# A change to a kernel

A Trainium2 kernel in raw Bass. Each change is traced through the code before it is run; then its result is given, and at the end why.

## The inputs

The reference program's inputs, by name, type and shape:

~~~text
x: float32 [1250, 512]
src: int32 [40000]
dst: int32 [40000]
L0_gnn_w_self: float32 [512, 512]
L0_gnn_w_neigh: float32 [512, 512]
L0_gnn_bias: float32 [512]
L0_gnn_gamma: float32 [512]
L0_gnn_beta: float32 [512]
L0_mix_w_qkv: float32 [512, 1536]
L0_mix_proj_mat: float32 [8, 64, 64]
L0_mix_w_proj: float32 [512, 512]
L0_mix_b_proj: float32 [512]
L0_ffn_ln_scale: float32 [512]
L0_ffn_ln_bias: float32 [512]
L0_ffn_shared_in_w: float32 [2048, 512]
L0_ffn_shared_out_w: float32 [512, 1024]
L0_ffn_shared_out_b: float32 [512]
L0_ffn_expert_in_w: float32 [2048, 512]
L0_ffn_expert_out_weight: float32 [8, 512, 1024]
L0_ffn_expert_out_bias: float32 [8, 512]
L0_ffn_group_gate_w: float32 [2, 512]
L0_ffn_expert_gate_w: float32 [8, 512]
L0_ffn_group_bias: float32 [2]
L0_ffn_expert_bias: float32 [8]
~~~

## The kernel

This version passes the check below. Parts that the changes do not touch are left out, as marked.

~~~python
from contextlib import ExitStack
import numpy as np
import concourse.bass as bass
from concourse import mybir
F32 = mybir.dt.float32
F16 = mybir.dt.float16
I32 = mybir.dt.int32
ALU = mybir.AluOpType
ACT = mybir.ActivationFunctionType
AX = mybir.AxisListType
NODES = 1250
EDGES = 40000
DIM = 512
HEADS = 8
HD = DIM // HEADS
HID = 1024
EXP = 8
EPG = 4
P = 125
TILES = NODES // P
C = DIM // 128
J = HID // 128
PAIRS = HEADS // 2
ETILES = EDGES // P
BLK = 114
NBLK = -(-NODES // BLK)
CHUNK = 32
HALF = NODES // 2
PACK = 4096
WID = -(-HALF // 4) * 4
DEG = WID
HB = WID // 2 + 2
GRP = 4
RING = 4
DVE_DST = (3, 7)
ACT_DST = tuple(n for n in range(CHUNK // GRP) if n not in DVE_DST)
CGRP = CHUNK // GRP
# ... lines 38 to 40 left out
WS = 256.0
HS = 16.0
NSLOT = 8
NSTG = 2
GROUPS = [(0, 4), (4, 4), (8, 2)]
# ... lines 46 to 50 left out
ST = 128
NT = (TOPK * NODES - EXP) // ST + EXP
NG = NT + 1
# ... lines 54 to 63 left out
def build(nc, a, out):
    with ExitStack() as ctx:
# ... lines 66 to 69 left out
        PS = ctx.enter_context(nc.psum_tensor("banks", [128, 8, 512], F32))
        ps = [PS[:, i, :] for i in range(8)]
        x = sb("x", [P, TILES, DIM])
        xnf = sb("xn", [128, TILES, DIM])
        xn = xnf[0:P]
        xT = sb("xT", [128, 2, C, NODES], F16)
        nacc, nagg = 2 * NBLK * DIM, 2 * C * NBLK * BLK
        big = sb("big", [128, nacc + nagg], F16)
        W = sb("W", [128, NSLOT, 2, 2048], F16)
# ... lines 79 to 81 left out
        scr = big[:, nacc:nacc + nagg].bitcast(F32)
        aggT = big[:, nacc:nacc + nagg].rearrange("p (s c n) -> p s c n", s=2, c=C)
        hT = big[:, 0:2 * J * NODES].rearrange("p (s j n) -> p s j n", s=2, j=J)
        wqk = stg[:, :, :].rearrange("p u n -> p (u n)").rearrange("p (k n) -> p k n", k=8)
        Wqp = W[:, NSLOT - 2:NSLOT, :, :].rearrange("p k s (c n) -> p s k c n", c=C)
        mscr = xnf[:, :, :].rearrange("p t d -> p (t d)")
        kph = mscr[0:P, 2048:3072].rearrange("p (b n) -> p b n", b=2)
        stv = mscr[0:P, 3072:3072 + 2 * PAIRS * 129].rearrange("p (b n) -> p b n", b=2)
# ... lines 90 to 92 left out
        xflat = xT[:, :, :, :].rearrange("p s c n -> p (s c n)")
# ... lines 94 to 96 left out
        def scr_v(t):
            return stv[:, t % 2, :].rearrange("p (r n) -> p r n", r=PAIRS)
        def attn(t):
            return mscr[0:P, 512 * (t % 2):512 * (t % 2) + 512].rearrange("p (z n) -> p z n", z=2)
        def attT(t):
            return mscr[:, 1024 + 1000 * (t % 2):2024 + 1000 * (t % 2)].bitcast(F16)[:, 0:2 * C * P].rearrange(
                "p (s c n) -> p s c n", s=2, c=C)
        ident = sb("ident", [128, 128])
# ... lines 105 to 111 stand in the diff
        rows = sb("rows", [1, 2, DIM])
        ob = sb("ob", [9, DIM])
        lnsb = sb("lnsb", [128, 2, C])
        gw = sb("gw", [128, C, 10])
        gws = sb("gws", [128, C, 2, 10], F16)
# ... lines 117 to 119 left out
        rs = sb("rs", [P, 8, TILES])
        L = sb("L", [P, TILES, 10])
        gt = sb("gt", [P, 16, TILES, EPG])
        ident16 = sb("ident16", [128, 128], F16)
# ... lines 124 to 148 left out
        ohs = [b[:, 0:GRP * 2 * HB].rearrange("p (k n) -> p k n", k=GRP) for b in ring]
# ... lines 150 to 152 left out
        xs = W[0:P, 1:4, :, :].rearrange("p u s n -> p (u s n)")[:, 0:2 * TILES * DIM].rearrange("p (s t n) -> p s t n", s=2, t=TILES)
# ... lines 154 to 173 left out
        S = {n: sem(n) for n in names}
# ... lines 175 to 179 left out
        turned = [PS[:, 2 * z:2 * z + 2, :].rearrange("p b (j n) -> p (b j) n", n=ST) for z in range(2)]
# ... lines 181 to 183 left out
        def _(sp):
            sp.dma_start(scr[0:80, 3940:4440].bitcast(I32), a["dst"].rearrange("(p n) -> p n", p=80)).then_inc(S["ld_edges"], 16)
# ... lines 186 to 190 left out
            sp.dma_start(wqk, a["wqkT"]).then_inc(S["ld_wqk"], 16)
            sp.wait_ge(S["pool_bd"], 1)
            for h in range(HEADS):
                r, o = h // 2, HD * (h % 2)
                sp.dma_start(projbd[o:o + HD, r, o:o + HD], a["proj_mat"][h]).then_inc(S["ld_bd"], 16)
            sp.dma_start(rows[0:1, 0, :], a["gnn_bias"]).then_inc(S["ld_small"], 16)
            sp.dma_start(rows[0:1, 1, :], a["b_proj"]).then_inc(S["ld_small"], 16)
            sp.dma_start(ob[:, :], a["ob"]).then_inc(S["ld_small"], 16)
            sp.dma_start(lnsb[:, :, :], a["lnsb"]).then_inc(S["ld_small"], 16)
            sp.dma_start(gw[:, :, :], a["gate"]).then_inc(S["ld_small"], 16)
            sp.dma_start(gam[:, :], a["gamma"].to_broadcast([P, DIM])).then_inc(S["ld_small"], 16)
            sp.dma_start(bet[:, :], a["beta"].to_broadcast([P, DIM])).then_inc(S["ld_small"], 16)
            sp.dma_start(gbias[:, :], a["gbias"].to_broadcast([P, 10])).then_inc(S["ld_small"], 16)
            sp.wait_ge(S["wp_mm"], 8)
# ... lines 205 to 214 left out
        def _(pool):
            n_ch = [0]
            def link(ins):
                n_ch[0] += 1
                ins.then_inc(S["pool_ch"], 1)
                pool.wait_ge(S["pool_ch"], n_ch[0])
            g = nc.gpsimd
            g.iota(scr[0:P, 0:WID].bitcast(I32), pattern=[[1, WID]], base=0, channel_multiplier=0).then_inc(S["iota_rdy"], 1)
            g.iota(scr[0:P, 1024:1024 + NBLK + 1].bitcast(I32), pattern=[[BLK, NBLK + 1]], base=0, channel_multiplier=0).then_inc(S["iota_rdy"], 1)
            g.iota(scr[0:80, 1040:1044].bitcast(I32), pattern=[[1, 4]], base=0, channel_multiplier=4).then_inc(S["iota_rdy"], 1)
            g.iota(scr[0:16, 1048:1049].bitcast(I32), pattern=[[1, 1]], base=0, channel_multiplier=1).then_inc(S["iota_rdy"], 1)
# ... lines 226 to 229 left out
            g.affine_select(out=ident[:, :], in_=ident[:, :], compare_op=ALU.not_equal, fill=1.0, base=0,
                            pattern=[[-1, 128]], channel_multiplier=1).then_inc(S["pool_const"], 1)
            g.affine_select(out=tri[:, :], in_=tri[:, :], compare_op=ALU.is_ge, fill=1.0, base=0,
                            pattern=[[-1, 128]], channel_multiplier=1).then_inc(S["pool_const"], 1)
            g.memset(projbd[:, :, :], 0.0).then_inc(S["pool_bd"], 1)
            g.memset(kvbd[:, :, :], 0.0).then_inc(S["pool_const"], 1)
            g.memset(aggacc[0:BLK], 0.0).then_inc(S["agg_add"], 1)
            g.memset(cntacc[:, :], 0.0).then_inc(S["deg_add"], 1)
            g.memset(dstT[:, ETILES:], -4096.0).then_inc(S["pool_const"], 1)
            g.memset(srcT[:, ETILES:], 0.0).then_inc(S["pool_const"], 1)
            g.memset(srcv[:, ETILES:], 0.0).then_inc(S["pool_const"], 1)
            g.iota(tokid[:, :], pattern=[[P, TILES]], base=0, channel_multiplier=1).then_inc(S["tok_zero"], 1)
            g.memset(zero_i[:, :], 0).then_inc(S["tok_zero"], 1)
            for t in range(TILES):
                pool.wait_ge(S["xs_h"], t + 1)
                g.tensor_tensor(xs[:, 1, t, :], xn[:, t, :], xs[:, 0, t, :], ALU.subtract).then_inc(S["xs_l"], 1)
            for t in range(TILES):
                for u in range(2):
                    n = 2 * t + u
                    pool.wait_ge(S["eh_h"], n + 1)
                    g.tensor_tensor(hrow[t % 2][:, HID + 512 * u:HID + 512 * (u + 1)], mscr[0:P, 1024 + 512 * u:1536 + 512 * u],
                                    hrow[t % 2][:, 512 * u:512 * (u + 1)], ALU.subtract).then_inc(S["eh_l"], 1)
# ... lines 252 to 259 left out
            def gathered(i):
                pool.wait_ge(g_in[i % 2], 16 * (i // 2 + 1))
                pool.nop().then_inc(S["g_rdy"], 1)
            n = 0
            for t0, nt in GROUPS:
                c0, w = t0 * P, nt * P
                for j in range(J):
                    pool.wait_ge(S["h_h"], n + 1)
                    g.tensor_tensor(hT[:, 1, j, c0:c0 + w], mscr[:, 1024 + 512 * (n % 2):1024 + 512 * (n % 2) + w],
                                    hT[:, 0, j, c0:c0 + w], ALU.subtract).then_inc(S["h_rdy"], 1)
# ... lines 270 to 284 left out
            for i in range(1, NG):
                if i + 1 < NG:
                    pool.wait_ge(S["turned"], i)
                    gather(i + 1)
                gathered(i)
            pool.nop().then_inc(S["g_rdy"], 1)
            pool.wait_ge(S["y_st"], 16 * (NT + 3))
            for t in range(TILES):
                for k in range(TOPK):
# ... lines 294 to 296 left out
                    g.indirect_dma_start(yg[n % 4], None, y_rows, bass.IndirectOffsetOnAxis(ap=sloti[:, 0, k, t:t + 1], axis=0)
                                         ).then_inc(yg_in[n % 4], 16)
        @block.scalar
        def _(act):
            s = nc.scalar
            def unit(u):
                act.wait_ge(stg_in[u % NSTG], 16 * (u // NSTG + 1))
                what = unit_needs(u)
                if what and what[0] == "expert":
                    act.wait_ge(S["me_mm"], ends[what[1]] + 1)
                elif what:
                    act.wait_ge(S[what[0]], what[1])
                s.activation(W[:, u % NSLOT, 0, :], stg[:, u % NSTG, :], ACT.Copy, scale=WS).then_inc(S["w_h"], 1)
            sq = [0]
            def sqrts(t0, nt):
                sq[0] += 1
# ... lines 313 to 332 stand in the diff
                k0 = act.value_load(tab[0:1, bass.ds(i, 1)], min_val=0, max_val=ETILES)
                b = act.value_load(tab[0:1, bass.ds(i + MAXCH, 1)], min_val=0, max_val=NBLK - 1)
                s.activation(iotaB[0], iotaD[:, :], ACT.Identity, bias=bbase[:, bass.ds(b, 1)]).then_inc(S["iota_b"], 1)
                act.wait_ge(S["iota_b"], i + 1)
                return k0
            def group(i, k0, n):
                act.wait_ge(S["oh_used"], i * CGRP + (n + 1))
                for k in range(GRP):
                    s.activation(dist[ACT_DST.index(n) % 2][:, k, :], iotaB[0], ACT.Abs, scale=-1.0, bias=dstT[:, bass.ds(k0 + (n * GRP + k), 1)]).then_inc(S["oh_dist"], 1)
                act.wait_ge(S["oh_dist"], (i * len(ACT_DST) + (ACT_DST.index(n) + 1)) * GRP)
                s.activation(ohd[n % RING], dist[ACT_DST.index(n) % 2], ACT.Relu, scale=-1.0, bias=one[0:P, 0:1]).then_inc(S["oh_d"], 1)
            def digits(i):
                act.wait_ge(S["dec_a"], 2 * i + 2)
                s.activation(Ccnt[:, 1, :], Ccnt[:, 1, :], ACT.Copy, scale=1.0 / PACK, bias=-ROUND).then_inc(S["dec_b"], 1)
            def counts_T(i, q):
                n = GROUPS[q][1]
# ... lines 349 to 369 stand in the diff
                chunk(2 * p + 3, 2 * p + 2)
            chunk(2 * npair + 2, 2 * npair + 1)
            digits(2 * npair + 2)
            for q in range(3):
                counts_T(2 * npair + 2, q)
            unit(U_V)
            def means_T(b):
                act.wait_ge(S["aT_mm"], b + 1)
                s.activation(aggT[:, 0, :, b * BLK:(b + 1) * BLK], ps[6 + b % 2][:, 0:C * BLK].rearrange("p (c n) -> p c n", c=C),
                             ACT.Copy).then_inc(S["aT_h"], 1)
            for t in range(TILES):
# ... lines 381 to 384 left out
                s.activation(mscr[0:P, o:o + 512], ps[2 * (t % 2)][0:P, :], ACT.Relu, scale=-1 / WS).then_inc(S["k_neg"], 1)
                s.activation(mscr[0:P, o + 512:o + 1024], ps[2 * (t % 2)][0:P, :], ACT.Relu, scale=1 / WS).then_inc(S["k_rel"], 1)
                act.wait_ge(S["k_neg"], t + 1)
                s.activation(mscr[0:P, o:o + 512], mscr[0:P, o:o + 512], ACT.Exp, scale=-1.0).then_inc(S["k_exp"], 1)
                if t >= 2:
                    act.wait_ge(S["kvacc_mm"], t - 1)
                s.activation(scr_v(t)[:, :, 0:128], ps[2 * (t % 2) + 1][0:P, :].rearrange("p (r n) -> p r n", r=PAIRS),
                             ACT.Copy, scale=1 / WS).then_inc(S["v_ev"], 1)
# ... lines 393 to 397 left out
            for r in range(PAIRS):
                for t0, nt in GROUPS:
# ... lines 400 to 405 left out
                    s.activation(mscr[:, o:o + w], ps[n % 4][:, 0:w], ACT.Relu, scale=-1 / WS).then_inc(S["q_neg"], 1)
                    s.activation(mscr[:, o + 512:o + 512 + w], ps[n % 4][:, 0:w], ACT.Relu, scale=1 / WS).then_inc(S["q_rel"], 1)
                    act.wait_ge(S["q_neg"], n + 1)
                    s.activation(mscr[:, o:o + w], mscr[:, o:o + w], ACT.Exp, scale=-1.0).then_inc(S["q_exp"], 1)
                    n += 1
            for t in range(TILES):
# ... lines 412 to 414 left out
                s.activation(attT(t)[:, 0], ps[6 + t % 2][:, 0:C * P].rearrange("p (c n) -> p c n", c=C), ACT.Copy).then_inc(S["tT_h"], 1)
                if 2 <= t <= 4:
                    unit(NSLOT - 4 + t)
            def gnn_out(t):
                act.wait_ge(S["gn_mm"], t + 1)
                s.copy(xn[:, t, :], ps[t % 4][0:P, :]).then_inc(S["gn_cp"], 1)
            def yT_high(n):
# ... lines 422 to 429 left out
                s.activation(xT[:, 0, c, t0 * P:t0 * P + w], ysc[:, o:o + w], ACT.Copy).then_inc(S["yT_h"], 1)
            def hid_e(t, us=(0, 1)):
                for u in us:
# ... lines 433 to 436 left out
                    s.activation(mscr[0:P, 512 * u:512 * (u + 1)], ps[2 * u][0:P, :], ACT.Silu, scale=1 / WS).then_inc(S["eh_silu"], 1)
# ... lines 438 to 440 left out
                    s.activation(hrow[t % 2][:, 512 * u:512 * (u + 1)], mscr[0:P, 1024 + 512 * u:1536 + 512 * u],
                                 ACT.Copy).then_inc(S["eh_h"], 1)
            act.wait_ge(S["tok_zero"], 2)
            act.dma_start(tok_of.rearrange("(p i) o -> p (i o)", p=128), zero_i[:, :]).then_inc(S["y_st"], 16)
            act.wait_ge(S["ld_small"], 16 * 8)
# ... lines 446 to 488 left out
            for t0, nt in GROUPS:
                w = nt * P
                for j in range(J):
# ... lines 492 to 494 left out
                    s.activation(mscr[:, 512 * (n % 2):512 * (n % 2) + w], ps[2 * (n % 2)][:, 0:w], ACT.Silu,
                                 scale=1 / WS).then_inc(S["h_silu"], 1)
                    act.wait_ge(S["h_f"], n + 1)
                    s.activation(hT[:, 0, j, t0 * P:t0 * P + w], mscr[:, 1024 + 512 * (n % 2):1024 + 512 * (n % 2) + w],
                                 ACT.Copy).then_inc(S["h_h"], 1)
# ... lines 500 to 504 left out
            ends, total = starts, starts[EXP - 1]
            def high(i):
                act.wait_ge(S["turned"], i + 1)
                s.activation(hgT[:, bass.ds(i % 2, 1), 0].rearrange("p z j n -> p (z j) n"), turned[0], ACT.Copy).then_inc(S["hg_h"], 1)
            def result(i):
                act.wait_ge(S["me_mm"], i + 1)
                act.wait_ge(S["y_st"], 16 * i + 16)
                s.activation(yb, ps[4][:, :], ACT.Copy).then_inc(S["y_cp"], 1)
                act.wait_ge(S["y_cp"], i + 1)
                act.dma_start(y_rows[bass.ds(i * ST, ST), :], yb).then_inc(S["y_st"], 16)
            act.wait_ge(S["turned"], 1)
            s.activation(hgT[:, 0, 0], turned[0], ACT.Copy).then_inc(S["hg_h"], 1)
# ... lines 517 to 525 left out
            with act.Fori(total + 1, NT + 2) as i:
                act.dma_start(y_rows[bass.ds(i * ST, ST), :], yb).then_inc(S["y_st"], 16)
        @block.vector
        def _(dve):
# ... lines 530 to 532 left out
            def link(ins):
                n_ch[0] += 1
                ins.then_inc(S["dve_ch"], 1)
                dve.wait_ge(S["dve_ch"], n_ch[0])
            def unit(u):
                dve.wait_ge(S["w_h"], u + 1)
                v.scalar_tensor_tensor(out=W[:, u % NSLOT, 1, :], in0=stg[:, u % NSTG, :], scalar=WS,
                                       in1=W[:, u % NSLOT, 0, :], op0=ALU.mult, op1=ALU.subtract).then_inc(S["w_rdy"], 1)
# ... lines 541 to 551 left out
            def stats(src, t0, nt, ready=None):
                for t in range(t0, t0 + nt):
                    if ready is not None:
# ... lines 555 to 560 left out
            def norm(g):
                t0, nt = GROUPS[g]
# ... lines 563 to 565 left out
                for t in range(t0, t0 + nt):
                    v.tensor_scalar(xn[:, t, :], x[:, t, :], mv[:, t, 0:1], rs[:, 5, t:t + 1], ALU.subtract,
                                    ALU.mult).then_inc(S["xn_rdy"], 1)
            def xT_low(t):
# ... lines 570 to 575 stand in the diff
            link(v.tensor_copy(dstT[:, 0:ETILES], dstT[:, 0:ETILES].bitcast(I32)))
            link(v.tensor_copy(srcT[:, 0:ETILES], srcT[:, 0:ETILES].bitcast(I32)))
            link(v.tensor_scalar(srcv[:, 0:ETILES], srcT[:, 0:ETILES], float(HALF), None, ALU.is_ge))
            link(v.scalar_tensor_tensor(out=srcT[:, 0:ETILES], in0=srcv[:, 0:ETILES], scalar=-float(HALF),
# ... lines 580 to 582 left out
            v.tensor_copy(iotaS[:, :], scr[0:P, 0:WID].bitcast(I32))
            v.tensor_copy(iotaD[:, :], scr[0:P, 0:BLK].bitcast(I32))
            link(v.tensor_copy(bbase[:, :], scr[0:P, 1024:1024 + NBLK + 1].bitcast(I32)))
            link(v.tensor_copy(scr[0:80, 1044:1048], scr[0:80, 1040:1044].bitcast(I32)))
            link(v.tensor_copy(scr[0:16, 1049:1050], scr[0:16, 1048:1049].bitcast(I32)))
            tnum, bnum = scr[0:80, 1044:1048], scr[0:NBLK, 1049:1050]
            tmin, tmax = scr[0:80, 1052:1056], scr[0:80, 1056:1060]
# ... lines 590 to 592 left out
            base = bbase[0:80, 0:NBLK].unsqueeze(2).to_broadcast([80, NBLK, 4])
            base1 = bbase[0:80, 1:NBLK + 1].unsqueeze(2).to_broadcast([80, NBLK, 4])
            ovl, ov2 = (scr[0:80, o:o + 44].rearrange("p (b q) -> p b q", b=NBLK) for o in (2048, 2096))
            link(v.tensor_tensor(ovl, tmax.unsqueeze(1).to_broadcast([80, NBLK, 4]), base, ALU.is_ge))
            link(v.tensor_tensor(ov2, tmin.unsqueeze(1).to_broadcast([80, NBLK, 4]), base1, ALU.is_lt))
            link(v.tensor_tensor(ovl, ovl, ov2, ALU.mult))
            big_t = 1024.0
            link(v.tensor_scalar(scr[0:80, 1060:1064], tnum, -1.0, big_t, ALU.mult, ALU.add))
            link(v.tensor_tensor(ov2, ovl, scr[0:80, 1060:1064].unsqueeze(1).to_broadcast([80, NBLK, 4]), ALU.mult))
            link(v.tensor_reduce(scr[0:80, 2144:2155], ov2, AX.X, ALU.max))
            link(v.tensor_scalar(scr[0:80, 1060:1064], tnum, 1.0, None, ALU.add))
            link(v.tensor_tensor(ov2, ovl, scr[0:80, 1060:1064].unsqueeze(1).to_broadcast([80, NBLK, 4]), ALU.mult))
            v.tensor_reduce(scr[0:80, 2160:2171], ov2, AX.X, ALU.max).then_inc(S["rng_T"], 1)
            norm(0)
            dve.wait_ge(S["rng_T"], 2)
            lohi = scr[0:NBLK, 2176:2180]
            link(v.tensor_reduce(lohi[:, 0:1], ps[4][0:NBLK, 0:80], AX.X, ALU.max))
            link(v.tensor_reduce(lohi[:, 1:2], ps[5][0:NBLK, 0:80], AX.X, ALU.max))
            link(v.tensor_scalar(lohi[:, 0:1], lohi[:, 0:1], -1.0, big_t, ALU.mult, ALU.add))
            link(v.tensor_tensor(lohi[:, 2:3], lohi[:, 1:2], lohi[:, 0:1], ALU.subtract))
# ... lines 613 to 618 stand in the diff
            link(v.tensor_copy(sx, ps[4][0:NBLK, 0:1]))
            link(v.tensor_tensor(se, sx, lohi[:, 2:3], ALU.add))
            gio = iotaS[0:NBLK, 0:MAXCH]
            m0, m1, m2 = (scr[0:NBLK, o:o + MAXCH] for o in (2304, 2304 + MAXCH, 2304 + 2 * MAXCH))
            link(v.tensor_scalar(m0, gio, sx, None, ALU.is_ge))
            link(v.tensor_scalar(m1, gio, se, None, ALU.is_lt))
            link(v.tensor_tensor(m0, m0, m1, ALU.mult))
            link(v.tensor_scalar(m1, gio, sx, float(CHUNK), ALU.subtract, ALU.mult))
# ... lines 627 to 634 stand in the diff
            link(v.tensor_copy(tab[0:1, MAXCH:2 * MAXCH], ps[5][0:1, 2 * MAXCH:3 * MAXCH]))
            nt_ = scr[0:1, 2184:2185]
            link(v.tensor_reduce(nt_, ps[5][0:1, 0:MAXCH], AX.X, ALU.add))
            link(v.tensor_scalar(nt_, nt_, 0.5, -0.25, ALU.mult, ALU.add))
            link(v.tensor_scalar(nt_, nt_, ROUND, -ROUND - 1.0, ALU.add, ALU.add))
            v.tensor_scalar(tab[0:1, 2 * MAXCH:2 * MAXCH + 1], nt_, 1.0, None, ALU.max).then_inc(S["tab_rdy"], 1)
# ... lines 641 to 668 stand in the diff
                dve.wait_ge(S["oh_used"], i * CGRP + (n + 1))
                for k in range(GRP):
                    col = bass.ds(k0 + (n * GRP + k), 1)
                    ins = v.tensor_scalar(ohs[n % RING][:, k, 0:WID], iotaS[:, :], srcT[:, col], srcv[:, col],
                                          ALU.is_equal, ALU.mult)
                if n in DVE_DST:
                    if n == DVE_DST[0]:
                        dve.wait_ge(S["iota_c"], i + 1)
                    ins = v.tensor_tensor(ohd[n % RING], iotaB[1 + z].unsqueeze(1).to_broadcast([P, GRP, BLK]),
                                          dstT[:, bass.ds(k0 + n * GRP, GRP)].unsqueeze(2).to_broadcast([P, GRP, BLK]), ALU.is_equal)
                ins.then_inc(S["oh_s"], 1)
            def decode(i, z):
                pv = [ps[2 * z + h][0:BLK, 0:HB] for h in range(2)]
                C1 = Ccnt[:, 1, :]
                dve.wait_ge(S["oh_used"], (i + 1) * CGRP + RING)
                pv = [ps[2 * z + h][0:BLK, 0:HB] for h in range(2)]
                for h in range(2):
                    v.tensor_scalar(C1[:, h * HB:(h + 1) * HB], pv[h], -(PACK / 2 - 48), ROUND * PACK, ALU.add, ALU.add).then_inc(S["dec_a"], 1)
            def decode_low(i, z):
                b = block_of(i)
                pv = [ps[2 * z + h][0:BLK, 0:HB] for h in range(2)]
                C0, C1 = Ccnt[:, 0, :], Ccnt[:, 1, :]
                dve.wait_ge(S["dec_b"], i + 1)
                for h in range(2):
                    v.scalar_tensor_tensor(out=C0[:, h * HB:(h + 1) * HB], in0=C1[:, h * HB:(h + 1) * HB], scalar=-float(PACK),
                                           in1=pv[h], op0=ALU.mult, op1=ALU.add).then_inc(S["dec_done"], 1)
                dve.wait_ge(S["dec_done"], 2 * i + 2)
                dve.wait_ge(S["deg_add"], i + 1)
                v.tensor_tensor(cntacc[:, bass.ds(b, 1)], cntacc[:, bass.ds(b, 1)], Ccnt[:, 0, DEG:DEG + 1], ALU.add).then_inc(S["deg_add"], 1)
            def counts_T(i, q):
                n = GROUPS[q][1]
                dve.wait_ge(S["ct_h"], i * 3 + (q + 1))
                v.tensor_tensor(CT[:, 1, 4 * q:4 * q + n, :], ps[6 + q % 2][0:P, 0:n * BLK].rearrange("p (t d) -> p t d", t=n),
                                CT[:, 0, 4 * q:4 * q + n, :], ALU.subtract).then_inc(S["ct_l"], 1)
            def accumulate(i):
                b = block_of(i)
# ... lines 705 to 733 stand in the diff
                chunk(2 * p + 3, 1, 2 * p + 2, 2 * p + 1)
            last = 2 * npair + 2
            chunk(last, 0, 2 * npair + 1, 2 * npair)
            accumulate(2 * npair + 1)
            decode(last, 0)
            decode_low(last, 0)
            for q in range(3):
# ... lines 741 to 746 stand in the diff
            link(v.tensor_scalar(cntacc[:, :], cntacc[:, :], 1.0, None, ALU.max))
            link(v.reciprocal(cntacc[:, :], cntacc[:, :]))
            for b in range(NBLK):
                v.tensor_scalar(aggacc[0:BLK, b, :], aggacc[0:BLK, b, :], cntacc[:, b:b + 1], None, ALU.mult).then_inc(S["an_rdy"], 1)
            def means_T(b):
                dve.wait_ge(S["aT_h"], b + 1)
                v.tensor_tensor(aggT[:, 1, :, b * BLK:(b + 1) * BLK], ps[6 + b % 2][:, 0:C * BLK].rearrange("p (c n) -> p c n", c=C),
                                aggT[:, 0, :, b * BLK:(b + 1) * BLK], ALU.subtract).then_inc(S["aT_rdy"], 1)
# ... lines 755 to 796 left out
            def attT_low(t):
                dve.wait_ge(S["tT_h"], t + 1)
                v.tensor_tensor(attT(t)[:, 1], ps[6 + t % 2][:, 0:C * P].rearrange("p (c n) -> p c n", c=C), attT(t)[:, 0],
                                ALU.subtract).then_inc(S["tT_rdy"], 1)
# ... lines 801 to 804 left out
            dve.wait_ge(S["q_rdy"], 3 * PAIRS)
# ... lines 806 to 826 left out
            def ffn_norm(t0, nt):
# ... lines 828 to 838 left out
                for t in ts:
                    v.tensor_scalar(xn[:, t, :], x[:, t, :], mv[:, t, 0:1], rs[:, 5, t:t + 1], ALU.subtract, ALU.mult).then_inc(S["y_rdy"], 1)
            def yT_low(n):
# ... lines 842 to 844 left out
                v.tensor_tensor(xT[:, 1, c, t0 * P:t0 * P + w], ysc[:, o:o + w], xT[:, 0, c, t0 * P:t0 * P + w],
                                ALU.subtract).then_inc(S["yT_rdy"], 1)
# ... lines 847 to 894 left out
            v.tensor_tensor(G(0), G(3), bc(mx), ALU.subtract).then_inc(S["gt_req"], 1)
# ... lines 896 to 924 left out
            def route():
                dve.wait_ge(S["rt_mm"], 1)
                before = ps[4][0:P, 0:EXP * TILES].rearrange("p (t e) -> p t e", t=TILES)
                total = ps[4][0:P, EXP * TILES:2 * EXP * TILES].rearrange("p (t e) -> p t e", t=TILES)
# ... lines 929 to 961 left out
            for t0, nt in GROUPS:
                w = nt * P
                for j in range(J):
# ... lines 965 to 967 left out
                    v.scalar_tensor_tensor(out=mscr[:, 1024 + 512 * (n % 2):1024 + 512 * (n % 2) + w], in0=ps[2 * (n % 2) + 1][:, 0:w],
                                           scalar=HS / WS, in1=mscr[:, 512 * (n % 2):512 * (n % 2) + w], op0=ALU.mult,
# ... lines 970 to 975 left out
            ends, total = starts, starts[EXP - 1]
            dve.wait_ge(S["turned"], 1)
            v.tensor_copy(hgT[:, 0, 1], turned[1]).then_inc(S["hg_l"], 1)
            unit(U_EXP + 4)
            unit(U_EXP + 5)
            for e in range(EXP):
                with dve.Fori(0 if e == 0 else starts[e - 1], ends[e]) as i:
                    dve.wait_ge(S["turned"], i + 2)
# ... lines 984 to 992 stand in the diff
                    dve.wait_ge(yg_in[n % 4], 16 * (n // 4 + 1))
                    if k == 0:
                        dve.wait_ge(S["so_add"], t + 1)
# ... lines 996 to 1001 left out
        def _(pe):
            te = nc.tensor
            def split3(dst, lhs, rhs, n, first, last, between=None):
                for c in range(n):
                    for k, (sl, sr) in enumerate(((0, 0), (0, 1), (1, 0))):
                        ins = te.matmul(dst, lhs(sl, c), rhs(sr, c), start=(first and c == 0 and k == 0),
                                        stop=(last and c == n - 1 and k == 2))
                        if between is not None:
                            between(3 * c + k)
                return ins
            def unitv(u, n=4):
                return lambda s, c: W[:, (u + c // 4) % NSLOT, s, (c % 4) * 512:(c % 4) * 512 + 512]
            def turn_x(t):
                pe.wait_ge(S["xn_rdy"], t + 1)
                if t >= 2:
                    pe.wait_ge(S["xT_rdy"], t - 1)
                for c in range(C):
                    ins = te.transpose(ps[6 + t % 2][:, c * P:(c + 1) * P], xn[:, t, c * 128:(c + 1) * 128], ident[0:P, 0:P])
                ins.then_inc(S["xT_mm"], 1)
            pe.wait_ge(S["pool_const"], 2)
# ... lines 1022 to 1046 stand in the diff
                if q == 0:
                    pe.wait_ge(S["dec_done"], 2 * i + 2)
                if q == 2:
                    pe.wait_ge(S["ct_l"], 3 * i + 1)
                for t in range(t0, t0 + n):
                    ins = te.transpose(ps[6 + q % 2][0:P, (t - t0) * BLK:(t - t0 + 1) * BLK],
                                       Ccnt[:, t // 5, (t % 5) * P:(t % 5 + 1) * P], ident[0:BLK, 0:BLK])
                ins.then_inc(S["ct_mm"], 1)
            def spread(i, t0, n):
                for t in range(t0, t0 + n):
# ... lines 1057 to 1062 stand in the diff
                                        stop=(t == TILES - 1 and k == 2))
                if t0 + n == TILES:
                    ins.then_inc(S["agg_mm"], 1)
            def count(i, z, before=None):
                for n in range(CGRP):
                    pe.wait_ge(S["oh_s"], i * CGRP + n + 1)
                    if n in ACT_DST:
                        pe.wait_ge(S["oh_d"], i * len(ACT_DST) + (ACT_DST.index(n) + 1))
                    for k in range(GRP):
                        for h in range(2):
                            ins = te.matmul(ps[2 * z + h][0:BLK, 0:HB], ohd[n % RING][:, k, :], ohs[n % RING][:, k, h * HB:(h + 1) * HB],
# ... lines 1074 to 1079 stand in the diff
                        turn_counts(before, 1)
                    if n == 3:
# ... lines 1082 to 1088 stand in the diff
            count(1, 1, 0)
            with pe.Fori(0, npair) as p:
                count(2 * p + 2, 0, 2 * p + 1)
                count(2 * p + 3, 1, 2 * p + 2)
# ... lines 1093 to 1096 left out
            def means_T(b):
# ... lines 1098 to 1100 left out
                for c in range(C):
                    ins = te.transpose(ps[6 + b % 2][:, c * BLK:(c + 1) * BLK], aggacc[0:BLK, b, c * 128:(c + 1) * 128], ident[0:BLK, 0:BLK])
                ins.then_inc(S["aT_mm"], 1)
            def xl(t):
                return lambda s, c: xT[:, s, c, t * P:(t + 1) * P]
# ... lines 1106 to 1113 left out
            pe.wait_ge(S["gws_rdy"], 1)
# ... lines 1115 to 1127 left out
            for r in range(PAIRS):
                for t0, nt in GROUPS:
                    if n >= 4:
                        pe.wait_ge(S["q_rel"], n - 3)
                    split3(ps[n % 4][:, 0:nt * P], lambda s, c: Wqp[:, s, 0, c, r * 128:(r + 1) * 128],
                           lambda s, c: xT[:, s, c, t0 * P:(t0 + nt) * P], C, True, True).then_inc(S["q_mm"], 1)
# ... lines 1134 to 1137 left out
            pe.wait_ge(S["q_rdy"], 3 * PAIRS)
# ... lines 1139 to 1203 left out
            pe.wait_ge(S["aT_rdy"], NBLK)
# ... lines 1205 to 1221 left out
            for t in range(4, TILES):
                hid_e(t, t == 4)
                if t == 8:
# ... lines 1225 to 1227 left out
                    te.matmul(ps[4][0:P, EXP * TILES:2 * EXP * TILES], ones[0:P, 0:P], sel, start=True, stop=True).then_inc(S["rt_mm"], 1)
# ... lines 1229 to 1247 left out
            def turn(rows):
# ... lines 1249 to 1251 left out
                ins.then_inc(S["turned"], 1)
            pe.wait_ge(S["etab_rdy"], 1)
            starts = [pe.value_load(etab[0:1, e:e + 1], min_val=e, max_val=NT - EXP + e) for e in range(1, EXP + 1)]
            ends, total = starts, starts[EXP - 1]
# ... lines 1256 to 1259 left out
            pe.wait_ge(S["g_rdy"], 1)
            turn(lambda o: hg2[:, o:o + 128])
            te.matmul(ps[4][:, :], ones[0:1, :], rows[0:1, 0, :], start=True, stop=True).then_inc(S["me_mm"], 1)
            for e in range(EXP):
                pe.wait_ge(S["w_rdy"], U_EXP + 2 * e + 2)
                with pe.Fori(0 if e == 0 else starts[e - 1], ends[e]) as i:
                    pe.wait_ge(S["hg_h"], i + 1)
                    pe.wait_ge(S["hg_l"], i + 1)
                    pe.wait_ge(S["g_rdy"], i + 2)
                    nx = pe.snap(((i + 1) % 2) * ROWW)
                    turn(lambda o: hg2[:, bass.ds(nx + o, 128)])
                    pe.wait_ge(S["y_cp"], i + 1)
                    cur = pe.snap((i % 2) * ROWW)
                    split3(ps[4][:, :], lambda s, c: hgT2[:, bass.ds(cur + (s * HID + c * 128), 128)], unitv(U_EXP + 2 * e), J,
# ... lines 1274 to 1287 stand in the diff
           L0_mix_proj_mat, L0_mix_w_proj, L0_mix_b_proj, L0_ffn_ln_scale, L0_ffn_ln_bias, L0_ffn_shared_in_w,
           L0_ffn_shared_out_w, L0_ffn_shared_out_b, L0_ffn_expert_in_w, L0_ffn_expert_out_weight,
           L0_ffn_expert_out_bias, L0_ffn_group_gate_w, L0_ffn_expert_gate_w, L0_ffn_group_bias, L0_ffn_expert_bias):
    def rows(w):
        return np.transpose(np.reshape(w, (-1, 128, w.shape[1])), (1, 0, 2))
    def units(w):
        w = rows(w)
# ... lines 1295 to 1329 left out
~~~

## The check

Each version is built for the chip and then run in the instruction-level simulator with its race detector on. The run must end, and the outputs must be finite and agree with the reference within bounds. A version can fail by a data race, a semaphore race, a deadlock, NaN or inf, wrong values, a read of memory that it has not written, or a refusal by the build. The simulator fills memory that was never written with NaN and refuses most reads of bytes that still belong to an earlier tile. The race detector takes semaphore waits and drains, with what follows from them, as order. Queue order serves between TensorE's matmuls and transposes, except in the row-tile case below; on another engine it does not order a compute instruction's write after an earlier compute instruction's read, whatever the distance. It also counts as data races, when nothing orders them, two engines on one PSUM bank and 32-partition quadrant, reads included; two matmuls from different row tiles of one tiling mode into one bank and quadrant; and two Pool instructions in which different Q7 cores both read or both write the same 16 partitions, the cores being counted from each operand's start partition. A wait on an engine's compute instruction covers its earlier compute instructions. Most reads of SBUF or PSUM bytes last written under another tensor's name are refused, padding included.

## Change 1, to the kernel above

~~~diff
--- before.py
+++ after.py
@@ -105,7 +105,7 @@
         tri = sb("tri", [128, 128])
         one = sb("one", [128, 1])
         ones = sb("ones", [128, 128])
-        projbd = W[:, 5, 0, 0:2 * PAIRS * 128].bitcast(F32).rearrange("p (r n) -> p r n", r=PAIRS)
+        projbd = scr[:, 2700:2700 + PAIRS * 128].rearrange("p (r n) -> p r n", r=PAIRS)
         kvbd = sb("kvbd", [128, PAIRS, 130])
         gam = sb("gam", [P, DIM])
         bet = sb("bet", [P, DIM])
@@ -313,20 +313,20 @@
                 act.wait_ge(S["sq_req"], sq[0])
                 s.activation(rs[:, 1, t0:t0 + nt], rs[:, 0, t0:t0 + nt], ACT.Sqrt).then_inc(S["sq_done"], 1)
             sqrts(*GROUPS[0])
-            sqrts(*GROUPS[1])
-            for t in range(TILES + 2):
+            for t in range(TILES):
+                if t == 2:
+                    sqrts(*GROUPS[1])
                 if t == 4:
                     sqrts(*GROUPS[2])
-                if t < TILES:
-                    act.wait_ge(S["xT_mm"], t + 1)
-                    s.activation(xT[:, 0, :, t * P:(t + 1) * P], ps[6 + t % 2][:, 0:C * P].rearrange("p (c n) -> p c n", c=C),
-                                 ACT.Copy).then_inc(S["xT_h"], 1)
-                    s.activation(xs[:, 0, t, :], xn[:, t, :], ACT.Copy).then_inc(S["xs_h"], 1)
-                if t >= 4:
-                    k = t - 4
-                    act.wait_ge(S["wp_mm"], k + 1)
-                    s.activation(Wqp[:, 0, k // 4, :, (k % 4) * 128:(k % 4) * 128 + 128],
-                                 ps[k % 2][:, :].rearrange("p (c n) -> p c n", c=C), ACT.Copy, scale=WS).then_inc(S["wp_h"], 1)
+                act.wait_ge(S["xn_rdy"], t + 1)
+                s.activation(xs[:, 0, t, :], xn[:, t, :], ACT.Copy).then_inc(S["xs_h"], 1)
+                act.wait_ge(S["xT_mm"], t + 1)
+                s.activation(xT[:, 0, :, t * P:(t + 1) * P], ps[6 + t % 2][:, 0:C * P].rearrange("p (c n) -> p c n", c=C),
+                             ACT.Copy).then_inc(S["xT_h"], 1)
+            def wp_high(k):
+                act.wait_ge(S["wp_mm"], k + 1)
+                s.activation(Wqp[:, 0, k // 4, :, (k % 4) * 128:(k % 4) * 128 + 128],
+                             ps[4 + k % 2][:, :].rearrange("p (c n) -> p c n", c=C), ACT.Copy, scale=WS).then_inc(S["wp_h"], 1)
             act.wait_ge(S["tab_rdy"], 1)
             npair = act.value_load(tab[0:1, 2 * MAXCH:2 * MAXCH + 1], min_val=1, max_val=MAXCH // 2 - 1)
             def onehots(i):
@@ -349,21 +349,26 @@
                 act.wait_ge(S["ct_mm"], i * 3 + (q + 1))
                 s.activation(CT[:, 0, 4 * q:4 * q + n, :], ps[6 + q % 2][0:P, 0:n * BLK].rearrange("p (t d) -> p t d", t=n),
                              ACT.Copy).then_inc(S["ct_h"], 1)
-            def chunk(i, before=None):
+            def chunk(i, before):
                 k0 = onehots(i)
                 for n in ACT_DST:
                     group(i, k0, n)
-                    if before is not None:
-                        if n == 2:
-                            digits(before)
-                        if n == 4:
-                            counts_T(before, 0)
-                            counts_T(before, 1)
-                        if n == 5:
-                            counts_T(before, 2)
+                    if n == 2:
+                        digits(before)
+                    if n == 4:
+                        counts_T(before, 0)
+                        counts_T(before, 1)
+                    if n == 5:
+                        counts_T(before, 2)
             act.wait_ge(S["pool_const"], 6)
             act.wait_ge(S["xs_l"], TILES)
-            chunk(0)
+            k0 = onehots(0)
+            for n in range(CGRP):
+                if n in ACT_DST:
+                    group(0, k0, n)
+                if n:
+                    wp_high(n - 1)
+            wp_high(CGRP - 1)
             chunk(1, 0)
             with act.Fori(0, npair) as p:
                 chunk(2 * p + 2, 2 * p + 1)
@@ -570,6 +575,11 @@
                 dve.wait_ge(S["xT_h"], t + 1)
                 v.tensor_tensor(xT[:, 1, :, t * P:(t + 1) * P], ps[6 + t % 2][:, 0:C * P].rearrange("p (c n) -> p c n", c=C),
                                 xT[:, 0, :, t * P:(t + 1) * P], ALU.subtract).then_inc(S["xT_rdy"], 1)
+            def ring_ready(g):
+                link(v.memset(ohs[g][:, :, DEG:DEG + 1], 1.0))
+                v.memset(ohs[g][:, :, DEG + 1:2 * HB], 0.0).then_inc(S["oh_used"], 1)
+            ring_ready(0)
+            ring_ready(1)
             dve.wait_ge(S["ld_edges"], 48)
             dn = scr[0:80, 1536:2036]
             link(v.tensor_copy(dn, scr[0:80, 3940:4440].bitcast(I32)))
@@ -613,6 +623,8 @@
             link(v.tensor_scalar(lohi[:, 2:3], lohi[:, 2:3], 0.0, CHUNK - 1 - (CHUNK - 1) / 2, ALU.max, ALU.add))
             link(v.tensor_scalar(lohi[:, 2:3], lohi[:, 2:3], 1.0 / CHUNK, ROUND, ALU.mult, ALU.add))
             v.tensor_scalar(lohi[:, 2:3], lohi[:, 2:3], -ROUND, None, ALU.add).then_inc(S["rng_S"], 1)
+            xT_low(0)
+            xT_low(1)
             norm(1)
             dve.wait_ge(S["rng_S"], 2)
             sx, se = scr[0:NBLK, 2181:2182], scr[0:NBLK, 2182:2183]
@@ -627,8 +639,8 @@
             link(v.tensor_scalar(m1, m1, lohi[:, 0:1], -float(ETILES), ALU.add, ALU.add))
             link(v.tensor_tensor(m1, m1, m0, ALU.mult))
             v.tensor_scalar(m2, m0, bnum, None, ALU.mult).then_inc(S["rng_sum"], 1)
-            for t in range(4):
-                xT_low(t)
+            xT_low(2)
+            xT_low(3)
             norm(2)
             dve.wait_ge(S["rng_sum"], 2)
             link(v.tensor_scalar(tab[0:1, 0:MAXCH], ps[5][0:1, MAXCH:2 * MAXCH], float(ETILES), None, ALU.add))
@@ -641,28 +653,16 @@
             def wp_low(k):
                 dve.wait_ge(S["wp_h"], k + 1)
                 sl = slice((k % 4) * 128, (k % 4) * 128 + 128)
-                v.scalar_tensor_tensor(out=Wqp[:, 1, k // 4, :, sl], in0=ps[k % 2][:, :].rearrange("p (c n) -> p c n", c=C),
+                v.scalar_tensor_tensor(out=Wqp[:, 1, k // 4, :, sl], in0=ps[4 + k % 2][:, :].rearrange("p (c n) -> p c n", c=C),
                                        scalar=WS, in1=Wqp[:, 0, k // 4, :, sl], op0=ALU.mult, op1=ALU.subtract).then_inc(S["wp_rdy"], 1)
-            for t in range(4, TILES + 2):
-                if t < TILES:
-                    xT_low(t)
-                if t >= 4:
-                    wp_low(t - 4)
-            dve.wait_ge(S["pool_const"], 1)
-            v.tensor_copy(ident16[:, :], ident[:, :])
-            dve.wait_ge(S["ld_small"], 16 * 8)
-            v.tensor_scalar(rows[0:1, :, :], rows[0:1, :, :], WS, None, ALU.mult)
-            v.tensor_scalar(ob[:, :], ob[:, :], WS * HS, None, ALU.mult)
-            link(v.tensor_scalar(gws[:, :, 0], gw[:, :, :], WS, None, ALU.mult))
-            v.scalar_tensor_tensor(out=gws[:, :, 1], in0=gw[:, :, :], scalar=WS, in1=gws[:, :, 0], op0=ALU.mult,
-                                   op1=ALU.subtract).then_inc(S["gws_rdy"], 1)
+            for t in range(4, TILES):
+                xT_low(t)
             dve.wait_ge(S["pool_const"], 6)
             dve.wait_ge(S["tab_rdy"], 1)
             npair = dve.value_load(tab[0:1, 2 * MAXCH:2 * MAXCH + 1], min_val=1, max_val=MAXCH // 2 - 1)
             dve.wait_ge(S["xs_l"], TILES)
-            for g in range(RING):
-                link(v.memset(ohs[g][:, :, DEG:DEG + 1], 1.0))
-                v.memset(ohs[g][:, :, DEG + 1:2 * HB], 0.0).then_inc(S["oh_used"], 1)
+            for g in range(2, RING):
+                ring_ready(g)
             def block_of(i):
                 return dve.value_load(tab[0:1, bass.ds(i + MAXCH, 1)], min_val=0, max_val=NBLK - 1)
             def group(i, z, k0, n):
@@ -705,29 +705,33 @@
                 dve.wait_ge(S["agg_add"], i + 1)
                 dve.wait_ge(S["agg_mm"], i + 1)
                 v.tensor_tensor(aggacc[0:BLK, bass.ds(b, 1), :], ps[4][0:BLK, :].unsqueeze(1), aggacc[0:BLK, bass.ds(b, 1), :], ALU.add).then_inc(S["agg_add"], 1)
-            def chunk(i, z=0, before=None, twice=None):
+            def begin(i, z):
                 k0 = dve.value_load(tab[0:1, bass.ds(i, 1)], min_val=0, max_val=ETILES)
                 b = block_of(i)
                 v.tensor_scalar(iotaB[1 + z], iotaD[:, :], bbase[:, bass.ds(b, 1)], None, ALU.add).then_inc(S["iota_c"], 1)
+                return k0
+            def chunk(i, z, before, twice=None):
+                k0 = begin(i, z)
                 for n in range(3):
                     group(i, z, k0, n)
                 if twice is not None:
                     accumulate(twice)
-                if before is not None:
-                    decode(before, 1 - z)
+                decode(before, 1 - z)
                 group(i, z, k0, 3)
-                if before is not None:
-                    decode_low(before, 1 - z)
+                decode_low(before, 1 - z)
                 group(i, z, k0, 4)
-                if before is not None:
-                    counts_T(before, 0)
-                    counts_T(before, 1)
+                counts_T(before, 0)
+                counts_T(before, 1)
                 group(i, z, k0, 5)
-                if before is not None:
-                    counts_T(before, 2)
+                counts_T(before, 2)
                 for n in range(6, CGRP):
                     group(i, z, k0, n)
-            chunk(0)
+            k0 = begin(0, 0)
+            for n in range(CGRP):
+                group(0, 0, k0, n)
+                if n:
+                    wp_low(n - 1)
+            wp_low(CGRP - 1)
             chunk(1, 1, 0)
             with dve.Fori(0, npair) as p:
                 chunk(2 * p + 2, 0, 2 * p + 1, 2 * p)
@@ -741,6 +745,14 @@
                 counts_T(last, q)
             unit(U_V)
             accumulate(last)
+            dve.wait_ge(S["pool_const"], 1)
+            v.tensor_copy(ident16[:, :], ident[:, :])
+            dve.wait_ge(S["ld_small"], 16 * 8)
+            v.tensor_scalar(rows[0:1, :, :], rows[0:1, :, :], WS, None, ALU.mult)
+            v.tensor_scalar(ob[:, :], ob[:, :], WS * HS, None, ALU.mult)
+            link(v.tensor_scalar(gws[:, :, 0], gw[:, :, :], WS, None, ALU.mult))
+            v.scalar_tensor_tensor(out=gws[:, :, 1], in0=gw[:, :, :], scalar=WS, in1=gws[:, :, 0], op0=ALU.mult,
+                                   op1=ALU.subtract).then_inc(S["gws_rdy"], 1)
             v.memset(stv.rearrange("p b (r n) -> p (b r) n", n=129)[:, :, 128:129], 1.0).then_inc(S["v_ones"], 1)
             dve.wait_ge(S["agg_add"], 2 * npair + 4)
             dve.wait_ge(S["deg_add"], 2 * npair + 4)
@@ -984,9 +996,13 @@
                     v.tensor_copy(hgT[:, bass.ds((i + 1) % 2, 1), 1].rearrange("p z j n -> p (z j) n"), turned[1]).then_inc(S["hg_l"], 1)
                 for u in late_units(e):
                     unit(u)
+            with dve.Fori(total, NG) as i:
+                dve.wait_ge(S["me_mm"], total + 1)
+                dve.wait_ge(S["g_rdy"], i + 2)
+                v.tensor_copy(rs[:, 0, 0:1], rs[:, 1, 0:1]).then_inc(S["turned"], 1)
             for t in range(TILES):
                 dve.wait_ge(S["so_mm"], t + 1)
-                v.scalar_tensor_tensor(out=x[:, t, :], in0=ps[4 + t % 2][0:P, :], scalar=1 / (WS * HS), in1=x[:, t, :],
+                v.scalar_tensor_tensor(out=x[:, t, :], in0=ps[5 - t % 2][0:P, :], scalar=1 / (WS * HS), in1=x[:, t, :],
                                        op0=ALU.mult, op1=ALU.add).then_inc(S["so_add"], 1)
                 for k in range(TOPK):
                     n = TOPK * t + k
@@ -1022,25 +1038,21 @@
             pe.wait_ge(S["rng_T"], 1)
             te.transpose(ps[4][0:NBLK, 0:80], scr[0:80, 2144:2155], ident[0:80, 0:80])
             te.transpose(ps[5][0:NBLK, 0:80], scr[0:80, 2160:2171], ident[0:80, 0:80]).then_inc(S["rng_T"], 1)
-            pe.wait_ge(S["rng_S"], 1)
-            te.matmul(ps[4][0:NBLK, 0:1], tri[0:NBLK, 0:NBLK], scr[0:NBLK, 2178:2179], start=True, stop=True).then_inc(S["rng_S"], 1)
-            for t in range(TILES + 2):
-                if t < TILES:
-                    turn_x(t)
+            for t in range(TILES):
+                turn_x(t)
                 if t == 1:
+                    pe.wait_ge(S["rng_S"], 1)
+                    te.matmul(ps[4][0:NBLK, 0:1], tri[0:NBLK, 0:NBLK], scr[0:NBLK, 2178:2179], start=True, stop=True).then_inc(S["rng_S"], 1)
+                if t == 3:
                     pe.wait_ge(S["rng_sum"], 1)
                     te.matmul(ps[5][0:1, 0:3 * MAXCH], ones[0:NBLK, 0:1], scr[0:NBLK, 2304:2304 + 3 * MAXCH], start=True, stop=True).then_inc(S["rng_sum"], 1)
-                if t >= 4:
-                    k = t - 4
-                    if k == 0:
-                        pe.wait_ge(S["ld_wqk"], 16)
-                        pe.wait_ge(S["ld_bd"], 16 * HEADS)
-                    if k >= 2:
-                        pe.wait_ge(S["wp_rdy"], k - 1)
-                    for c in range(C):
-                        ins = te.matmul(ps[k % 2][:, c * 128:(c + 1) * 128], wqk[:, k, c * 128:(c + 1) * 128], projbd[:, k % 4, :],
-                                        start=True, stop=True)
-                    ins.then_inc(S["wp_mm"], 1)
+            def fold(k):
+                if k >= 2:
+                    pe.wait_ge(S["wp_rdy"], k - 1)
+                for c in range(C):
+                    ins = te.matmul(ps[4 + k % 2][:, c * 128:(c + 1) * 128], wqk[:, k, c * 128:(c + 1) * 128], projbd[:, k % 4, :],
+                                    start=True, stop=True)
+                ins.then_inc(S["wp_mm"], 1)
             npair = pe.value_load(tab[0:1, 2 * MAXCH:2 * MAXCH + 1], min_val=1, max_val=MAXCH // 2 - 1)
             def turn_counts(i, q):
                 t0, n = GROUPS[q]
@@ -1057,6 +1069,7 @@
                     if t % 4 == 0:
                         pe.wait_ge(S["ct_l"], 3 * i + (t // 4 + 1))
                     if t == 0:
+                        pe.wait_ge(S["wp_rdy"], 8)
                         pe.wait_ge(S["agg_add"], i + 1)
                     for k, (sl, sr) in enumerate(((0, 0), (0, 1), (1, 0))):
                         ins = te.matmul(ps[4][0:BLK, :], CT[:, sl, t, :], xs[:, sr, t, :], start=(t == 0 and k == 0),
@@ -1074,6 +1087,7 @@
                                             start=(n == 0 and k == 0), stop=(n == CGRP - 1 and k == GRP - 1))
                     ins.then_inc(S["oh_used"], 1)
                     if before is None:
+                        fold(n)
                         continue
                     if n == 2:
                         turn_counts(before, 0)
@@ -1082,7 +1096,8 @@
                         turn_counts(before, 2)
                     if n >= 3:
                         spread(before, 2 * (n - 3), 2)
-            pe.wait_ge(S["wp_rdy"], 8)
+            pe.wait_ge(S["ld_wqk"], 16)
+            pe.wait_ge(S["ld_bd"], 16 * HEADS)
             pe.wait_ge(S["pool_const"], 6)
             pe.wait_ge(S["xs_l"], TILES)
             count(0, 0)
@@ -1274,14 +1289,12 @@
                            True, True).then_inc(S["me_mm"], 1)
             pe.wait_ge(S["w_rdy"], U_SOUT + 2)
             pe.wait_ge(S["h_rdy"], 3 * J)
-            with pe.Fori(total, NG) as i:
-                pe.wait_ge(S["g_rdy"], i + 2)
-                pe.nop().then_inc(S["turned"], 1)
-            pe.wait_ge(S["y_cp"], total + 1)
             for t in range(TILES):
+                if t == 1:
+                    pe.wait_ge(S["y_cp"], total + 1)
                 if t >= 2:
                     pe.wait_ge(S["so_add"], t - 1)
-                d = ps[4 + t % 2][0:P, :]
+                d = ps[5 - t % 2][0:P, :]
                 te.matmul(d, cntT[:, t * P:(t + 1) * P], ob[:, :], start=True, stop=False)
                 split3(d, lambda s, c: hT[:, s, c, t * P:(t + 1) * P], unitv(U_SOUT), J, False, True).then_inc(S["so_mm"], 1)
 def arrays(x, src, dst, L0_gnn_w_self, L0_gnn_w_neigh, L0_gnn_bias, L0_gnn_gamma, L0_gnn_beta, L0_mix_w_qkv,
~~~

### Trace

1. Hunks in order.
 - `projbd`: from W slot 5 to `scr[:, 2700:3212]`.
 - ACT head: the xs copy now waits `xn_rdy`; `sqrts(*GROUPS[1])` moves to t == 2; `wp_high` reads banks 4/5 instead of 0/1.
 - ACT chunk 0 is unrolled, with a `wp_high` after each group.
 - DVE: `ring_ready(0)` and `(1)` come first, 2 and 3 after `xs_l`; `xT_low` calls are respread; the ident16/rows/ob/gws setup moves behind `accumulate(last)`; chunk 0 is unrolled with `wp_low`.
 - DVE tail: a `Fori(total, NG)` increments `turned`; shared-out banks swap to `5 - t % 2`.
 - PE: rng matmuls sit at t == 1 and t == 3; `fold(n)` runs inside `count(0, 0)`; `spread` gains `wp_rdy` 8; the tail `turned` loop goes, and `y_cp` is waited at t == 1.

2. `projbd` bytes. NBLK = 11, nagg = 2·4·11·114 = 10032 F16 = 5016 F32, so 3212 fits. Printed scr users: 0:628, 1024–1064, 1536:2036, 2048–2185, 2304:2304+3·MAXCH, 3940:4440. Overlap needs MAXCH above 132. MAXCH is defined on a line left out; `ps[5][0:1, 0:3 * MAXCH]` in one bank bounds it at 170 only, but 320 tiles in chunks of 32 over 11 blocks need a couple of dozen. Writers are the Pool memset (`pool_bd`) and the eight DMAs; PE waits `ld_bd` 16·8 = 128. The later overwrite is aggT[:, 1], by DVE's `means_T`, which waits `aT_h`; ACT's `means_T` waits `aT_mm` before that, a PE increment after every fold.

3. Does the head deadlock? DVE: rng_T 1, norm(0), rng_T 2, rng_S 1, xT_low(0), xT_low(1), norm(1), rng_S 2, rng_sum, xT_low(2), (3), norm(2), tab, xT_low(4..9). PE: turn_x(0), turn_x(1), rng_S matmul, turn_x(2) (needs `xT_rdy` 1), turn_x(3), rng_sum matmul, turn_x(4) (needs `xn_rdy` 5 from norm(1), `xT_rdy` 3). ACT at t = 2 waits for group 1's sqrt request; DVE reaches norm(1) once `xT_h` is 2, set at t = 1. At t = 4 the third request needs `xT_h` 4, set at t = 3. Every wait points to earlier work. The lines inside `stats` and `norm` are left out, but a request made earlier only helps.

4. Does PE still load `npair` after the table is written? The old `wp_rdy` waits gave that. Now turn_x(9) waits `xT_rdy` 8, and xT_low(7) follows the `tab_rdy` instruction on DVE; a wait on an engine's compute instruction covers its earlier compute instructions. Ordered.

5. Banks 4 and 5 before the folds. DVE reads the transposes into lohi before `rng_S` 1, so the matmul into bank 4 is clear. `rng_sum` 1 likewise precedes the bank 5 matmul. The last DVE reads there (sx, tab, nt_) precede `oh_s` 1, which PE awaits in count(0) before fold(0).

6. Chunk 0 by hand. PE n=0: oh_s 1, oh_d 1, `oh_used` to 5, fold(0) in bank 4. n=1: fold(1) in bank 5. n=2: fold(2) waits `wp_rdy` 1: DVE does group 0, group 1, wp_low(0), which needs `wp_h` 1; ACT does group 0, group 1, wp_high(0), which needs `wp_mm` 1. Met.
 Middle, n=4: DVE group 3, wp_low(2) needs fold(2), which needs oh_s 3; then group 4 needs `oh_used` 5. ACT's n=3 has no group and runs wp_high(2); its n=4 needs `oh_used` 5. Met.
 Last: fold(7) needs `wp_rdy` 6, which is wp_low(5) after group 6; wp_high(7) and wp_low(7) follow. No cycle.

7. Is there a PSUM conflict there? Bank 4+k%2 passes fold(k) → wp_high(k) (`wp_mm`) → wp_low(k) (`wp_h`) → fold(k+2) (`wp_rdy` k+1). Counts use banks 0/1. A `start=True` clears bits only in its own bank, as the Trainium skill's page on PSUM says, and the fold's four column blocks do not accumulate on one another. `spread` enters bank 4 after `pe.wait_ge(S["wp_rdy"], 8)`, which closes wp_low(6) and wp_high(6).

8. wqk lives in stg and is now read later. SP reloads stg only past `sp.wait_ge(S["wp_mm"], 8)`, so all folds are done. PE waits `ld_wqk` before count(0).

9. Early `ring_ready(0)` and `(1)`. Could rings 0 and 1 overlap xn or projbd? The ring's definition is left out. The split (2 and 3 stay behind `xs_l`) and the removal of projbd from slot 5 fit rings 0 and 1 lying in W slots, but no printed line proves it. `oh_used` is 4 before PE's first increment, since oh_s 1 follows all four on DVE. ACT's `oh_used` ≥ 1 now covers less DVE work; ACT independently holds `tab_rdy` (iotaD, bbase, dstT), `pool_const` 6, `xs_l` 10 and `xT_mm` 10, so xn is released by Pool and PE as well. Of the DVE work left uncovered, xT_low(8) and xT_low(9) touch only xT and banks 6/7.

10. Banks 6/7 at `turn_counts(0, 0)`: the `dec_done` 2 wait follows xT_low(9) on DVE.

11. Late setup. `gws_rdy` is waited by PE before the gate. rows and ob have printed consumers only in late PE phases, ident16 none; `gws_rdy` comes after all these writes on DVE. SP issues the `ld_small` loads before its `wp_mm` wait, so no cycle. The link counter is not advanced inside a printed Fori.

12. `turned`: PE makes 1 + total increments. DVE starts after `me_mm` total+1, the last PE product, so its increments are ordered behind PE's. Pool's iteration total+1 is met by PE's total+1; then `g_rdy` reaches total+2 and DVE's i = total raises `turned` to total+2. The last i = NG−1 needs `g_rdy` NG+1, given by Pool's final nop. No circle.

13. The new copy writes `rs[:, 0, 0:1]` and reads `rs[:, 1, 0:1]`, both written long before and used by the ACT sqrts that DVE awaited. In the loop no iteration writes what another reads. Iterations NG−3 to NG−1 are repeated same-byte writes with no wait between. Is that a race? The check's stated exception is a write after a read; write after write on an in-order engine is not named. A small residue.

14. Tail banks: t = 0 goes to bank 5 while ACT may still read bank 4; t = 1 writes bank 4 after `y_cp` total+1; t ≥ 2 waits `so_add` t−1. DVE reads the same `5 - t % 2`. The turn banks are 0 to 3. Consistent.

15. Weighing: no printed line yields a failure. The riskiest new access is the fold into banks 4/5 beside running counts, closed by the oh_s, `wp_rdy` and `spread` waits; after it come the unseen ring placement and the repeated rs write. A pass is expected.

Verdict before the run: it passes the check (chance of passing: 80 in 100).

### Result

The version failed with a data race.

~~~text
RaceCondition: Single-core race (core 0)
WRITE(rs) without proper synchronization with prior op WRITE(rs) which is DVE instruction #1058, but this WRITE is only synchronized with DVE instructions through #1057.
Prior Instruction I-7071 : DVE TensorCopy wait:S[g_rdy]>=R[DVE_tmp_7068] out=[dt.float32@rs_set:[[80, 125], [1, 1]]] in=[dt.float32@rs_set+10:[[80, 125], [1, 1]]]  update:S[turned]++1
Current Instruction I-7071 : DVE TensorCopy wait:S[g_rdy]>=R[DVE_tmp_7068] out=[dt.float32@rs_set:[[80, 125], [1, 1]]] in=[dt.float32@rs_set+10:[[80, 125], [1, 1]]]  update:S[turned]++1
~~~

## Trying a fix

Step 13 found it. I-7071, the `rs` copy in `Fori(total, NG)`, races with its own previous iteration: #1058 is the prior write, and waits cover only #1057. The drain loop must order each write behind the last; waiting on its own `turned` increment supplies that.

~~~diff
--- before.py
+++ after.py
@@ -999,4 +999,5 @@
             with dve.Fori(total, NG) as i:
                 dve.wait_ge(S["me_mm"], total + 1)
+                dve.wait_ge(S["turned"], i + 1)
                 dve.wait_ge(S["g_rdy"], i + 2)
                 v.tensor_copy(rs[:, 0, 0:1], rs[:, 1, 0:1]).then_inc(S["turned"], 1)
~~~

At i = total the wait is met by PE's total + 1 increments; afterwards the previous copy supplies count i + 1, so both unguarded repeats at the end become ordered and no cycle arises. Later `turned` increments follow this wait, so no semaphore race is added. The remaining risk is a second fault in the tail, such as the swapped shared-out banks, or a register shortage from another loop-dependent wait. Both look small. Chance of passing: 88 in 100.

The patched version passed the check.

The run confirms that the added `turned` wait orders the copies; it was not run on a chip. The patch cures the reported race and keeps every part of the change. Earlier trips were already ordered through Pool, so there the wait is redundant. A signal that writes nothing, such as the removed `pe.nop()`, would need no such order. No other printed place needs mending.

## Why change 1 failed

The deciding rule comes from the check: waits and drains make order, and among compute instructions queue order serves only between TensorE's matmuls and transposes, outside the row-tile case. Before the change the signal was `pe.nop()`, which writes nothing. A chip would not be harmed, by the code: each trip stores the same unchanged value, and no printed later line reads it. This was not run on a chip.

The trace in hindsight. Step 13 had the place, "Iterations NG−3 to NG−1 are repeated same-byte writes with no wait between", and then closed on "write after write on an in-order engine is not named". That took the stated case of a write after a read for the whole rule. An unordered pair of DVE writes to one place is a race here, whatever the values.

The printed `if i + 1 < NG:` in Pool's loop shows where the chain breaks: trip NG−1 has no wait for `turned`, so copy NG−2 is ordered only after copies up to NG−4. Copy NG−1 gains no later cover from Pool's final nop. These counts take `gathered(0)` to stand in the lines left out before that loop.

Step 15's "no printed line yields a failure" fails for the same reason, and so does its ranking of the folds as the riskiest new access. Step 12's counts for `turned` and `g_rdy` hold, but they settle progress, not the order between the copies. The same counts show that the patched version's wait for i + 1 can be met on each trip.

To carry over. When a signal in a loop moves to an instruction that writes, on any engine but TensorE, trace the semaphore chain from each trip to the one before, the last trips included where a peer's wait is conditional. Equal values do not stop this checker from reporting two unordered writes.
